# Keep five experts' split weights in SBUF instead of a DRAM round trip, with reordered piece conversion, expert loads and per-iteration issue order

A Trainium2 kernel in raw Bass, reviewed for correctness before it was run.

## The reference

~~~python
import numpy as np
import jax
import jax.numpy as jnp
def _softmax(x, axis=-1):
    return jax.nn.softmax(x, axis=axis)
def _gelu(x):
    return jax.nn.gelu(x, approximate=True)
def _silu(x):
    return jax.nn.silu(x)
def _sigmoid(x):
    return jax.nn.sigmoid(x)
def _layernorm(x, axis=-1, eps=1e-05):
    m = jnp.mean(x, axis=axis, keepdims=True)
    v = jnp.var(x, axis=axis, keepdims=True)
    return (x - m) / jnp.sqrt(v + eps)
def _scatter_add(tgt, idx, src, axis=0):
    return tgt.at[idx].add(src)
def _segment_sum(src, seg, n):
    return jax.ops.segment_sum(src, seg, n)
kernel_name = 'mk_adaln_ffn_d2_seqx_r4_a8d78d'
def setup_inputs(seed: int=0):
    np.random.seed(seed)
    _w = jnp.asarray
    def _rec_inputs():
        import jax
        import jax.numpy as jnp
        _rk = jax.random.key(seed)
        x = -7.109e-05 + 0.9999 * jax.random.normal(jax.random.fold_in(_rk, 1), (8, 512, 256), jnp.float32)
        _lenS = 512 - jax.random.randint(jax.random.fold_in(_rk, 7), (8,), 0, max(1, 512 // 4) + 1, jnp.int32)
        _lenS2 = 512 - jax.random.randint(jax.random.fold_in(_rk, 8), (8,), 0, max(1, 512 // 4) + 1, jnp.int32)
        itok_B_0_3 = jax.random.randint(jax.random.fold_in(_rk, 11), (8,), 0, 4, jnp.int32)
        itok_B_0_8 = jax.random.randint(jax.random.fold_in(_rk, 12), (8,), 0, 9, jnp.int32)
        return (x, itok_B_0_3, itok_B_0_8)
    x, itok_B_0_3, itok_B_0_8 = _rec_inputs()
    def _L0_cond_setup():
        import jax, jax.numpy as jnp
        import numpy as np
        D = 256
        RANK = 16
        ALPHA = 16.0
        SCALING = ALPHA / RANK
        N_LANG = 4
        B, S = (32, 512)
        key = jax.random.key(seed)
        k1, k2, k3, k4, k5 = jax.random.split(key, 5)
        x = jax.random.normal(k1, (B, S, D), dtype=jnp.float32)
        language_ids = jax.random.randint(k2, (B,), 0, N_LANG, dtype=jnp.int32)
        lora_A = jax.random.normal(k3, (N_LANG, RANK, D), dtype=jnp.float32) * 0.02
        lora_B = jax.random.normal(k4, (N_LANG, D, RANK), dtype=jnp.float32) * 0.02
        lang_embed = jax.random.normal(k5, (N_LANG, D), dtype=jnp.float32) * 0.02
        return {'x': x, 'language_ids': language_ids, 'lora_A': lora_A, 'lora_B': lora_B, 'lang_embed': lang_embed}
    _L0_cond_all = _L0_cond_setup()
    _L0_cond_in = {k: v for k, v in _L0_cond_all.items() if k in ('lora_A', 'lora_B', 'lang_embed')}
    del _L0_cond_all
    def _L0_ffn_setup():
        import jax, jax.numpy as jnp
        import numpy as np
        QMAX = 127.0
        def _ste_round(v):
            return v + jax.lax.stop_gradient(jnp.round(v) - v)
        def _act_fake_quant(x, clip_factor):
            scale = jax.nn.sigmoid(clip_factor) * jnp.max(jnp.abs(x)) / QMAX
            return jnp.clip(_ste_round(x / scale), -QMAX - 1.0, QMAX) * scale
        def _weight_fake_quant(w):
            scale = jnp.max(jnp.abs(w), axis=1, keepdims=True) / QMAX
            return jnp.clip(_ste_round(w / scale), -QMAX - 1.0, QMAX) * scale
        key = jax.random.key(seed)
        k1, k2, k3, k4 = jax.random.split(key, 4)
        B, S, H, I = (8, 2048, 256, 704)
        return {'x': jax.random.normal(k1, (B, S, H), dtype=jnp.float32), 'clip_x': jnp.full((1,), 4.0, dtype=jnp.float32), 'clip_down': jnp.full((1,), 4.0, dtype=jnp.float32), 'w_gate': jax.random.normal(k2, (I, H), dtype=jnp.float32) * 0.02, 'w_up': jax.random.normal(k3, (I, H), dtype=jnp.float32) * 0.02, 'w_down': jax.random.normal(k4, (H, I), dtype=jnp.float32) * 0.02}
    _L0_ffn_all = _L0_ffn_setup()
    _L0_ffn_in = {k: v for k, v in _L0_ffn_all.items() if k in ('clip_x', 'clip_down', 'w_gate', 'w_up', 'w_down')}
    del _L0_ffn_all
    def _L1_cond_setup():
        import jax, jax.numpy as jnp
        import numpy as np
        LN_EPS = 1e-05
        key = jax.random.key(seed)
        ks = jax.random.split(key, 8)
        B, S, H, A, L = (32, 512, 256, 64, 10)
        return {'hidden_states': jax.random.normal(ks[0], (B, S, H), dtype=jnp.float32), 'language_ids': jax.random.randint(ks[1], (B,), 0, L, dtype=jnp.int64), 'W1': jax.random.normal(ks[2], (L, H, A), dtype=jnp.float32) * (1.0 / np.sqrt(H)), 'b1': jnp.zeros((L, A), dtype=jnp.float32), 'W2': jax.random.normal(ks[3], (L, A, H), dtype=jnp.float32) * (1.0 / np.sqrt(A)), 'b2': jnp.zeros((L, H), dtype=jnp.float32), 'gamma': jnp.ones((L, H), dtype=jnp.float32), 'beta': jnp.zeros((L, H), dtype=jnp.float32)}
    _L1_cond_all = _L1_cond_setup()
    _L1_cond_in = {k: v for k, v in _L1_cond_all.items() if k in ('W1', 'b1', 'W2', 'b2', 'gamma', 'beta')}
    del _L1_cond_all
    def _L1_ffn_setup():
        import jax, jax.numpy as jnp
        import numpy as np
        NUM_EXPERTS_TOTAL = 9
        TOP_K = 2
        key = jax.random.key(seed)
        k0, k1, k2, k3, k4 = jax.random.split(key, 5)
        B, S, H, I = (2, 512, 256, 704)
        E = NUM_EXPERTS_TOTAL
        x = jax.random.normal(k0, (B, S, H), dtype=jnp.float32)
        Wr = jax.random.normal(k1, (H, E), dtype=jnp.float32) * 0.02
        Wg = jax.random.normal(k2, (E, H, I), dtype=jnp.float32) * 0.02
        Wu = jax.random.normal(k3, (E, H, I), dtype=jnp.float32) * 0.02
        Wd = jax.random.normal(k4, (E, I, H), dtype=jnp.float32) * 0.02
        return {'x': x, 'Wr': Wr, 'Wg': Wg, 'Wu': Wu, 'Wd': Wd}
    _L1_ffn_all = _L1_ffn_setup()
    _L1_ffn_in = {k: v for k, v in _L1_ffn_all.items() if k in ('Wr', 'Wg', 'Wu', 'Wd')}
    del _L1_ffn_all
    return {'x': x, 'itok_B_0_3': itok_B_0_3, 'itok_B_0_8': itok_B_0_8, 'L0_cond_lora_A': _L0_cond_in['lora_A'], 'L0_cond_lora_B': _L0_cond_in['lora_B'], 'L0_cond_lang_embed': _L0_cond_in['lang_embed'], 'L0_ffn_clip_x': _L0_ffn_in['clip_x'], 'L0_ffn_clip_down': _L0_ffn_in['clip_down'], 'L0_ffn_w_gate': _L0_ffn_in['w_gate'], 'L0_ffn_w_up': _L0_ffn_in['w_up'], 'L0_ffn_w_down': _L0_ffn_in['w_down'], 'L1_cond_W1': _L1_cond_in['W1'], 'L1_cond_b1': _L1_cond_in['b1'], 'L1_cond_W2': _L1_cond_in['W2'], 'L1_cond_b2': _L1_cond_in['b2'], 'L1_cond_gamma': _L1_cond_in['gamma'], 'L1_cond_beta': _L1_cond_in['beta'], 'L1_ffn_Wr': _L1_ffn_in['Wr'], 'L1_ffn_Wg': _L1_ffn_in['Wg'], 'L1_ffn_Wu': _L1_ffn_in['Wu'], 'L1_ffn_Wd': _L1_ffn_in['Wd']}
def reference(x, itok_B_0_3, itok_B_0_8, L0_cond_lora_A, L0_cond_lora_B, L0_cond_lang_embed, L0_ffn_clip_x, L0_ffn_clip_down, L0_ffn_w_gate, L0_ffn_w_up, L0_ffn_w_down, L1_cond_W1, L1_cond_b1, L1_cond_W2, L1_cond_b2, L1_cond_gamma, L1_cond_beta, L1_ffn_Wr, L1_ffn_Wg, L1_ffn_Wu, L1_ffn_Wd):
    import jax
    import jax.numpy as jnp
    def _L0_cond_ref(x, language_ids, lora_A, lora_B, lang_embed):
        import jax, jax.numpy as jnp
        import numpy as np
        D = 256
        RANK = 16
        ALPHA = 16.0
        SCALING = ALPHA / RANK
        N_LANG = 4
        B, S = (32, 512)
        A = lora_A[language_ids]
        Bm = lora_B[language_ids]
        emb = lang_embed[language_ids]
        t = jnp.einsum('bsd,brd->bsr', x, A)
        lora_out = jnp.einsum('bsr,bdr->bsd', t, Bm) * SCALING
        return lora_out + emb[:, None, :]
    def _L0_ffn_ref(x, clip_x, clip_down, w_gate, w_up, w_down):
        import jax, jax.numpy as jnp
        import numpy as np
        QMAX = 127.0
        def _ste_round(v):
            return v + jax.lax.stop_gradient(jnp.round(v) - v)
        def _act_fake_quant(x, clip_factor):
            scale = jax.nn.sigmoid(clip_factor) * jnp.max(jnp.abs(x)) / QMAX
            return jnp.clip(_ste_round(x / scale), -QMAX - 1.0, QMAX) * scale
        def _weight_fake_quant(w):
            scale = jnp.max(jnp.abs(w), axis=1, keepdims=True) / QMAX
            return jnp.clip(_ste_round(w / scale), -QMAX - 1.0, QMAX) * scale
        xq = _act_fake_quant(x, clip_x[0])
        gate = jnp.einsum('bsh,ih->bsi', xq, _weight_fake_quant(w_gate))
        up = jnp.einsum('bsh,ih->bsi', xq, _weight_fake_quant(w_up))
        h = _act_fake_quant(jax.nn.silu(gate) * up, clip_down[0])
        return jnp.einsum('bsi,hi->bsh', h, _weight_fake_quant(w_down))
    def _L1_cond_ref(hidden_states, language_ids, W1, b1, W2, b2, gamma, beta):
        import jax, jax.numpy as jnp
        import numpy as np
        LN_EPS = 1e-05
        w1 = W1[language_ids]
        w2 = W2[language_ids]
        h = jnp.einsum('bsh,bha->bsa', hidden_states, w1) + b1[language_ids][:, None, :]
        h = jax.nn.relu(h)
        adapted = jnp.einsum('bsa,bah->bsh', h, w2) + b2[language_ids][:, None, :]
        x = hidden_states + adapted
        mean = jnp.mean(x, axis=-1, keepdims=True)
        var = jnp.mean(jnp.square(x - mean), axis=-1, keepdims=True)
        normed = (x - mean) * jax.lax.rsqrt(var + LN_EPS)
        return normed * gamma[language_ids][:, None, :] + beta[language_ids][:, None, :]
    def _L1_ffn_ref(x, Wr, Wg, Wu, Wd):
        import jax, jax.numpy as jnp
        import numpy as np
        NUM_EXPERTS_TOTAL = 9
        TOP_K = 2
        B, S, H = x.shape
        E = NUM_EXPERTS_TOTAL
        T = B * S
        logits = jnp.einsum('bsh,he->bse', x, Wr)
        probs = jax.nn.softmax(logits, axis=-1)
        topk_w, topk_idx = jax.lax.top_k(probs, TOP_K)
        topk_w = topk_w / jnp.sum(topk_w, axis=-1, keepdims=True)
        xf = x.reshape(T, H)
        wf = topk_w.reshape(T, TOP_K)
        idxf = topk_idx.reshape(T, TOP_K)
        cw = jnp.zeros((T, E), dtype=x.dtype).at[jnp.arange(T)[:, None], idxf].add(wf)
        gate = jax.nn.silu(jnp.einsum('th,ehi->tei', xf, Wg))
        hidden = gate * jnp.einsum('th,ehi->tei', xf, Wu)
        out = jnp.einsum('tei,eih,te->th', hidden, Wd, cw)
        return out.reshape(B, S, H)
    x = x + _L0_ffn_ref(_L0_cond_ref(x, itok_B_0_3, L0_cond_lora_A, L0_cond_lora_B, L0_cond_lang_embed), L0_ffn_clip_x, L0_ffn_clip_down, L0_ffn_w_gate, L0_ffn_w_up, L0_ffn_w_down)
    x = x + _L1_ffn_ref(_L1_cond_ref(x, itok_B_0_8, L1_cond_W1, L1_cond_b1, L1_cond_W2, L1_cond_b2, L1_cond_gamma, L1_cond_beta), L1_ffn_Wr, L1_ffn_Wg, L1_ffn_Wu, L1_ffn_Wd)
    return x
_drawn_inputs = setup_inputs
def setup_inputs(seed=0):
    import zlib
    import numpy as np
    out = dict(_drawn_inputs(seed))
    spreads = {'L1_cond_b1': (0.0, 2.0),
     'L1_cond_b2': (0.0, 2.0),
     'L1_cond_gamma': (1.0, 0.6),
     'L1_cond_beta': (0.0, 2.0)}
    factors = {'L0_cond_lora_A': 8.0,
     'L0_cond_lora_B': 8.0,
     'L0_cond_lang_embed': 8.0,
     'L0_ffn_w_gate': 8.0,
     'L0_ffn_w_up': 8.0,
     'L0_ffn_w_down': 8.0,
     'L1_cond_W1': 27.208,
     'L1_cond_W2': 24.544,
     'L1_ffn_Wr': 23.944,
     'L1_ffn_Wg': 21.336,
     'L1_ffn_Wu': 8.0,
     'L1_ffn_Wd': 8.0}
    for name, (base, spread) in spreads.items():
        noise = np.random.default_rng([zlib.crc32(name.encode()), seed]).standard_normal(out[name].shape)
        drawn = base * np.exp(spread * noise) if base else spread * noise
        out[name] = jnp.asarray(drawn.astype(out[name].dtype))
    for name, factor in factors.items():
        out[name] = (out[name] * factor).astype(out[name].dtype)
    return out
~~~

## The kernel before

This version passed the check below.

Parts that the change does not touch are left out, as marked.

~~~python
from contextlib import ExitStack
import concourse.bass as bass
from concourse import mybir
P = 128
T = 4096
H = 256
I = 704
NB = 8
E = 9
REG = T + P
TILES = T * 2 // P + E - 1
DUMMY = E * REG
ROWS = DUMMY + P
PAY = 260
EW = 4 * I + 6 * H
MAGIC = 12582912.0
ALU = mybir.AluOpType
ACT = mybir.ActivationFunctionType
F32 = mybir.dt.float32
BF16 = mybir.dt.bfloat16
I32 = mybir.dt.int32
F16 = mybir.dt.float16
AX = mybir.AxisListType.X
AXY = mybir.AxisListType.XY
RMAX = bass.bass_isa.ReduceOp.max
CW = [P] * 5 + [I - 5 * P]
PW = [2 * I, 2 * I, 6 * H]
EXPO = 0x7F800000
SLOT = 6 * H
class Queues:
# ... lines 31 to 35 left out
    def wait(self, eng, marks):
        for name, value in marks:
            if self.seen[eng].get(name, 0) < value:
                self.seen[eng][name] = value
                s = self.sems[name]
                self.lists[eng].append(lambda e, s=s, v=value: e.wait_ge(s, v))
    def put(self, eng, name, waits, build, by=1):
        self.wait(eng, [w for w in waits if w is not None])
        if name is None:
            self.lists[eng].append(build)
            return None
        if name not in self.sems:
            self.sems[name] = self.ctx.enter_context(self.nc.semaphore("s_" + name))
            self.count[name] = 0
        self.count[name] += by
        s = self.sems[name]
        self.lists[eng].append(lambda e: build(e).then_inc(s, by))
        return (name, self.count[name])
    def dma(self, eng, name, waits, build):
        return self.put(eng, name, waits, build, 16)
def build_program(nc, x, xT, id0, id1, loraA, loraB, emb, clips, wg, wu, wd, W1, b1, W2, b2, gam, bet,
                  Wr, Wg, Wu, Wd, out):
    ctx = ExitStack()
    with ctx:
        q = Queues(nc, ctx)
        put, dma = q.put, q.dma
        Ws = nc.dram_tensor("halves", (E, P, EW), F32, kind="Internal").ap()
        Xs = nc.dram_tensor("rows", (ROWS, PAY), F32, kind="Internal").ap()
        big = ctx.enter_context(nc.sbuf_tensor("big", [P, E * EW], F32))
        small = ctx.enter_context(nc.sbuf_tensor("small", [P, 14000], F32))
        ps = ctx.enter_context(nc.psum_tensor("ps", [P, 8, 512], F32))
        psf = ps[:, :, :].rearrange("p a b -> p (a b)")
        bigf = big[:, :]
        bigh = bigf.bitcast(F16)
        def carve(base, at, shape, dt=F32):
            n = 1
            for s in shape:
# ... lines 73 to 92 left out
        RB = carve(small, a, [E])
# ... lines 94 to 110 left out
        SD = carve(small, a, [H])
# ... lines 112 to 121 left out
        AT = carve(small, a, [NB, 32])
        BT = carve(small, a, [NB, H])
# ... lines 124 to 152 left out
        R = [carve(small, a, [4, E]) for _ in range(9)]
        RC = [carve(small, a, [4]) for _ in range(12)]
        OH = carve(small, a, [2, 36], BF16)
# ... lines 156 to 158 left out
        GE = carve(small, a, [TILES, E])
        GA = carve(small, a, [TILES, E])
# ... lines 161 to 163 left out
        U = [carve(small, a, [TILES]) for _ in range(3)]
# ... lines 165 to 176 left out
        hc = [carve(small, a, [4]) for _ in range(4)]
        identh = carve(small, a, [P], F16)
        assert a[0] <= 14000, a
        hB = bigf[:, 0:8 * 3072].rearrange("p (b c n) -> p b c n", b=8, c=6)
        cT = bigf[:, 8 * 3072:8 * 3072 + 8192].rearrange("p (b c) -> p b c", b=8)
        stage = bigf[:, 8 * EW:8 * EW + 4352]
        stg = stage[:, 0:1536].rearrange("p (c n) -> p c n", c=6)
        stu = stage[:, 1536:3072].rearrange("p (c n) -> p c n", c=6)
        std = bigf[:, 32768:32768 + 1408].rearrange("p (c n) -> p c n", c=2)
        qg = stage[:, 3072:3072 + 768].bitcast(BF16).rearrange("p (c n) -> p c n", c=6)
        qd = stage[:, 0:704].bitcast(BF16).rearrange("p (c n) -> p c n", c=2)
        k0 = put("pool", "const", [], lambda e: e.memset(ident, 0.0))
        put("pool", "const", [], lambda e: e.memset(tri, 0.0))
        put("pool", "const", [], lambda e: e.memset(onesb, 1.0))
        put("pool", "const", [], lambda e: e.memset(onesf, 1.0))
        put("pool", "const", [], lambda e: e.memset(mhalf, -0.5))
        k0 = put("pool", "const", [], lambda e: e.memset(padT, 0.0))
        put("pool", "const", [k0], lambda e: e.affine_select(out=ident, in_=ident, compare_op=ALU.not_equal,
            fill=1.0, base=0, pattern=[[-1, P]], channel_multiplier=1))
        put("pool", "const", [], lambda e: e.affine_select(out=tri, in_=tri, compare_op=ALU.is_ge,
            fill=1.0, base=0, pattern=[[-1, P]], channel_multiplier=1))
        put("pool", "const", [], lambda e: e.iota(D4, [[0, 4], [-1, E]], base=E, channel_multiplier=0,
            allow_small_or_imprecise_dtypes=True))
        put("pool", "const", [], lambda e: e.iota(RB, [[REG, E]], base=0, channel_multiplier=0,
            allow_small_or_imprecise_dtypes=True))
        put("pool", "const", [], lambda e: e.iota(base, [[REG, E]], base=0, channel_multiplier=0,
            allow_small_or_imprecise_dtypes=True))
        put("pool", "const", [], lambda e: e.iota(io72, [[1, TILES]], base=0, channel_multiplier=0,
            allow_small_or_imprecise_dtypes=True))
        put("pool", "const", [], lambda e: e.iota(pcol, [[0, 1]], base=0, channel_multiplier=1,
            allow_small_or_imprecise_dtypes=True))
        k0 = put("pool", "const", [k0], lambda e: e.iota(padT[:, 259:260].bitcast(I32), [[0, 1]], base=T,
                 channel_multiplier=1))
        kid = put("pool", "const", [k0], lambda e: e.tensor_copy(identb, ident))
        for z in (wgT, wuT):
            kz = put("dve", "edge", [], lambda e, z=z: e.memset(z[:, :, I:6 * P], 0.0))
        put("dve", "edge", [], lambda e: e.memset(stg[64:128, 5, :], 1.0))
        kedge = put("dve", "edge", [], lambda e: e.memset(stu[64:128, 5, :], 1.0))
        pieces = [(e_, j) for e_ in range(E) for j in range(3)]
        EARLY = 12
        hl, stored = {}, {}
        def slot_in(n):
            o = n * SLOT if n < EARLY else 8 * 3072 + ((n - EARLY) % 3) * SLOT
            return bigf[:, o:o + PW[pieces[n][1]]]
        def slot_out(n):
            o = (EARLY + n % 4) * SLOT if n < EARLY else 8 * EW + ((n - EARLY) % 2) * SLOT
            return bigf[:, o:o + PW[pieces[n][1]]]
        def half_load(n, waits):
            e_, j = pieces[n]
            v, nm = slot_in(n), f"hl{n % 6}"
            waits = [*waits, hl.get(("hi", n - 6)), hl.get(("lo", n - 6))]
            if j < 2:
                hl["in", n] = dma("sp", nm, waits, lambda e: e.dma_start(v, (Wg, Wu)[j][e_]))
            else:
                v3 = v.rearrange("p (c n) -> p c n", c=6)
                dma("sp", nm, waits, lambda e: e.dma_start(v3[:, 0:5, :], Wd[e_, 0:640].rearrange("(c p) n -> p c n", p=P)))
                for r in range(2):
                    hl["in", n] = dma("sp", nm, [], lambda e, r=r: e.dma_start(v3[64 * r:64 * r + 64, 5, :], Wd[e_, 640:704]))
        def half_sum(n, waits):
            v = slot_in(n)
            junk = slot_out(n).bitcast(F16)[:, 0:PW[pieces[n][1]]]
            m = put("act", "hsum", [hl["in", n], stored.get(n - (4 if n < EARLY else 2)), *waits], lambda e: e.activation(
                junk, v, ACT.Abs, accum_out=wsum[:, n:n + 1]))
            m = put("pool", "htop", [m], lambda e: e.partition_all_reduce(wtop[:, n:n + 1], wsum[:, n:n + 1], P, RMAX))
            hl["top", n] = m
        def pow2(name, waits, top, un, scl):
            m = put("dve", name, waits, lambda e: e.tensor_scalar(un.bitcast(I32), top.bitcast(I32), EXPO, None, ALU.bitwise_and))
            m = put("dve", name, [m], lambda e: e.tensor_scalar(un, un, 2.0 ** -100, 2.0 ** -14, ALU.max, ALU.mult))
            return put("dve", name, [m], lambda e: e.reciprocal(scl, un))
        def half_scale(n):
            hl["sc", n] = pow2("hsc", [hl["top", n]], wtop[:, n:n + 1], wun[:, n:n + 1], wsc[:, n:n + 1])
        def half_hi(n):
            w = PW[pieces[n][1]]
            hl["hi", n] = put("act", "hhi", [hl["sc", n]], lambda e: e.activation(
                slot_out(n).bitcast(F16)[:, 0:w], slot_in(n), ACT.Copy, scale=wsc[:, n:n + 1]))
        def half_lo(n):
            e_, j = pieces[n]
            w = PW[j]
            v, o = slot_in(n), slot_out(n).bitcast(F16)
            hi, lo = o[:, 0:w], o[:, w:2 * w]
            hl["lo", n] = m = put("dve", "hlo", [hl["hi", n]], lambda e: e.scalar_tensor_tensor(
                lo, v, wsc[:, n:n + 1], hi, ALU.mult, ALU.subtract))
            if j == 2:
                m = put("dve", "hlo", [m], lambda e: e.tensor_copy(lo[64:128, 5 * H:6 * H], hi[64:128, 5 * H:6 * H]))
            ov = slot_out(n).rearrange("p (a n) -> p a n", a=2)
            dv = Ws[e_].rearrange("p (a n) -> p a n", a=2)[:, :, j * I:j * I + w // 2]
            stored[n] = dma("sp", f"hst{n % 4 if n < EARLY else 4 + n % 2}", [m], lambda e: e.dma_start(dv, ov))
        dma("sp", "ids", [], lambda e: e.dma_start(ids[0:1, 0:8], id0))
        lid = dma("sp", "ids", [], lambda e: e.dma_start(ids[0:1, 8:16], id1))
        def load_w(name, dst, src):
            dma("sp", name, [], lambda e: e.dma_start(dst[:, 0:5, :], src[0:640].rearrange("(c p) h -> p c h", p=P)))
            return dma("sp", name, [], lambda e: e.dma_start(dst[0:64, 5, :], src[640:704]))
        lg = load_w("wg", stg, wg)
        lu = load_w("wu", stu, wu)
        lx = []
        cdone = [None] * NB
        tdone = [None] * NB
        def load_x(b, waits):
            lx.append(dma("sp", f"xin{b % 2}", waits, lambda e: e.dma_start(
                xin[:, b % 2], xT[:, :, 512 * b:512 * b + 512].rearrange("c p n -> p c n"))))
        load_x(0, [])
        load_x(1, [])
        ld = dma("sp", "wd", [], lambda e: e.dma_start(std, wd.rearrange("(c p) i -> p c i", p=P)))
        dma("sp", "clip", [], lambda e: e.dma_start(cl[:, 0:1], clips[0].partition_broadcast(P)))
        lcl = dma("sp", "clip", [], lambda e: e.dma_start(cl[:, 1:2], clips[1].partition_broadcast(P)))
        for n in range(3):
            half_load(n, [])
        lp = []
        for b in range(NB):
            def three(e, b=b):
# ... lines 287 to 289 left out
                e.dma_start(BT[0:16, b:b + 1, :], loraB[bass.ds(v, 1)].rearrange("a r d -> r a d")).then_inc(s, 16)
                return e.dma_start(embS[:, b:b + 1, :], emb[bass.ds(v, 1)].rearrange("a p k -> p a k"))
            if "lora" not in q.sems:
                q.sems["lora"] = ctx.enter_context(nc.semaphore("s_lora"))
                q.count["lora"] = 0
            q.count["lora"] += 32
            m = dma("sp", "lora", [lid], three)
            lp.append(m)
        lora = lp[-1]
        for n in range(3, 6):
            half_load(n, [])
        lwr = dma("sp", "wr", [], lambda e: e.dma_start(WrS, Wr))
        lpad = dma("sp", "pad", [k0], lambda e: e.dma_start(out[T:T + P, :], padT[:, 0:H]))
        lpad = dma("sp", "pad", [k0], lambda e: e.dma_start(Xs[DUMMY:DUMMY + P, :], padT))
        def quant_w(j, st, n, qb, landed, free):
            m = put("dve", "wq", [landed, kedge], lambda e: e.tensor_reduce(swg[:, j, 0:n], st, AX, ALU.max,
                                                                            apply_absolute_value=True))
# ... lines 307 to 352 left out
        for i in range(NB + 2):
# ... lines 354 to 378 left out
            if 1 <= i <= NB:
# ... lines 380 to 389 left out
                kmx = put("dve", "mx", [cdone[b]], lambda e, b=b: e.tensor_reduce(
                    mx[:, b:b + 1], cT[:, b, :], AX, ALU.max, apply_absolute_value=True))
        def scale(col, parts, mark, n):
            m = put("dve", "sc", [mark], lambda e: e.tensor_reduce(sc[:, col:col + 1], parts, AX, ALU.max))
            m = put("pool", "par", [m], lambda e: e.partition_all_reduce(sc[:, col + 1:col + 2], sc[:, col:col + 1], P, RMAX))
# ... lines 395 to 401 left out
        S = 16
# ... lines 403 to 406 left out
        def load_l1(b):
# ... lines 408 to 417 left out
            if name not in q.sems:
                q.sems[name] = ctx.enter_context(nc.semaphore("s_" + name))
# ... lines 420 to 433 left out
        def quant_x(b):
            m = put("act", "xm", [kx, cdone[b]], lambda e: e.activation(cT[:, b, :], cT[:, b, :], ACT.Copy, bias=MAGIC,
                                                                       scale=sc[:, 1:2]))
            m = put("dve", "xq", [m, gu_use.get(b - 2)], lambda e: e.tensor_scalar(
                xq[:, b % 2, :], cT[:, b, :], MAGIC + 127.0, MAGIC, ALU.min, ALU.subtract))
            xqd[b] = put("dve", "xq", [m], lambda e: e.tensor_scalar(xq[:, b % 2, :], xq[:, b % 2, :], -128.0, None,
                                                                     ALU.max))
        quant_x(0)
        n = 0
        for b in range(NB):
            for c in range(6):
                w, s = P, n % 4
                first = [kz, *halved, cdone[NB - 1], ev, ksd, tdone[NB - 1], xqd[b]]
                for j, wT in enumerate((wgT, wuT)):
                    for k in range(2):
                        m = put("pe", "gu", [*first, (sil if j == 0 else freeu).get(n - 4)],
                                lambda e, j=j, k=k, wT=wT, w=w, s=s, b=b, c=c: e.matmul(
                                    ps[0:w, 4 * j + s, :], wT[:, k, P * c:P * c + w],
                                    xq[:, b % 2, 512 * k:512 * k + 512], start=(k == 0), stop=(k == 1)))
                gu_use[b] = m
                sil[n] = put("act", "sil", [m, kcs, prod.get(n - 4)], lambda e, w=w, s=s, c=c: e.activation(
                    sgb[0:w, s, :], ps[0:w, s, :], ACT.Silu, scale=cs[0:w, 0, c:c + 1]))
                if c in (0, 2, 4):
                    freeu[n] = k = put("act", "ub", [m, kcs, prod.get(n - 4)], lambda e, s=s, c=c, n_=n // 2: e.activation(
                        ub[:, n_ % 2, :], ps[:, 4 + s, :], ACT.Copy, scale=cs[:, 1, c:c + 1]))
                    prod[n] = put("pool", "prodp", [k, sil[n]], lambda e, s=s, c=c, b=b, n_=n // 2: e.tensor_tensor(
                        hB[:, b, c, :], ub[:, n_ % 2, :], sgb[:, s, :], ALU.mult))
                    pooled = prod[n]
                else:
                    freeu[n] = prod[n] = put("dve", "prod", [sil[n], m, kedge], lambda e, w=w, s=s, c=c, b=b: e.scalar_tensor_tensor(
                        hB[0:w, b, c, :], ps[0:w, 4 + s, :], cs[0:w, 1, c:c + 1], sgb[0:w, s, :], ALU.mult, ALU.mult))
                n += 1
                if c == 1 and b + 1 < NB:
                    quant_x(b + 1)
            khm = put("dve", "hmx", [prod[n - 1], pooled], lambda e, b=b: e.tensor_reduce(hmx[:, b:b + 1], hB[:, b], AXY, ALU.max,
                                                                                 apply_absolute_value=True))
        kh = scale(2, hmx, khm, 1)
        ksd = put("dve", "dg", [kh, ksd], lambda e: e.tensor_scalar(SD, SD, sc[:, 2:3], None, ALU.mult))
        l0 = [kh, gu_use[NB - 1], sil[n - 1]]
        wload = []
        freed = {}
        def load_expert(e_, waits):
            o = e_ * EW
            wload.append(dma("sp", f"ew{e_}", [*waits, *(stored[3 * e_ + j] for j in range(3))],
                             lambda e: e.dma_start(bigf[:, o:o + EW], Ws[e_])))
        def st_hy(s):
            v = hB[:, s // 2, :, 256 * (s % 2):256 * (s % 2) + 256]
            tk["hy", s] = put("act", "hy", [kh], lambda e: e.activation(v, v, ACT.Copy, bias=MAGIC, scale=sc[:, 3:4]))
        def st_hq(s):
            v = hB[:, s // 2, :, 256 * (s % 2):256 * (s % 2) + 256]
            m = put("dve", "hq", [mk("hy", s), mk("pd", s - 2), *l0], lambda e: e.tensor_scalar(
                hq[:, s % 2], v, MAGIC + 127.0, MAGIC, ALU.min, ALU.subtract))
            tk["hq", s] = put("dve", "hq", [m], lambda e: e.tensor_scalar(
                hq[:, s % 2], hq[:, s % 2], -128.0, None, ALU.max))
        def st_down(s):
            for t in range(2):
                for c in range(6):
                    w = CW[c]
                    tk["pd", s] = put("pe", "pd", [*l0, mk("hq", s), mk("x1", s - 2)], lambda e, t=t, c=c, w=w: e.matmul(
                        ps[:, s % 2, 256 * t:256 * t + 256], hq[0:w, s % 2, c, P * t:P * t + P], wdT[0:w, c, :],
                        start=(c == 0), stop=(c == 5)))
        def st_free(s):
            if s % 2 == 0:
                return
            for e_ in range(5):
                if min(-(-(e_ + 1) * EW // 3072), 8) == s // 2 + 1 and e_ < 4:
                    load_expert(e_, [mk("hq", s), ev, xqd[NB - 1]])
        def st_x1(s):
            v = x1[:, s % 3, :]
            m = put("dve", "x1", [mk("pd", s), ksd, mk("y", s - 3), mk("xst", s - 3)], lambda e: e.tensor_tensor(
                v.rearrange("p (t n) -> p t n", t=2), ps[:, s % 2, :].rearrange("p (t n) -> p t n", t=2),
                SD.rearrange("p (a n) -> p a n", a=1).to_broadcast([P, 2, H]), ALU.mult))
            tk["x1", s] = put("dve", "x1", [m, mk("xk", s)], lambda e: e.tensor_tensor(v, v, xk[:, s % 2, :], ALU.add))
        def st_xst(s):
            v = x1[:, s % 3, :]
            tk["xst", s] = dma("sp", f"xst{s % 3}", [tk["x1", s]], lambda e: e.dma_start(
                out[256 * s:256 * s + 256, :].rearrange("(t p) n -> p t n", p=P), v.rearrange("p (t n) -> p t n", t=2)))
        def st_px(s):
            for t in range(2):
                for k in range(2):
                    m = put("pe", "px", [tk["x1", s], mk("x1T", s - 1)], lambda e, t=t, k=k: e.transpose(
                        ps[:, 2, 256 * k + P * t:256 * k + P * t + P], x1[:, s % 3, 256 * t + P * k:256 * t + P * k + P], ident))
            tk["px", s] = m
        def st_x1T(s):
            tk["x1T", s] = put("act", "x1T", [mk("px", s), mk("hd", s - 2)], lambda e: e.activation(x1T[:, s % 2, :], ps[:, 2, :], ACT.Copy))
        def st_hd(s):
            b = s // 2
            for k in range(2):
                tk["hd", s] = put("pe", "hd", [mk("x1T", s), mk("par", b), mk("relu", s - 1)], lambda e, k=k: e.matmul(
                    ps[0:64, 3, 0:256], W1S[:, b % 3, 64 * k:64 * k + 64], x1T[:, s % 2, 256 * k:256 * k + 256],
                    start=(k == 0), stop=(k == 1)))
        def st_relu(s):
            b = s // 2
            tk["relu", s] = put("act", "relu", [tk["hd", s], mk("par", b), mk("ad", s - 2)], lambda e: e.activation(
                hT1[0:64, s % 2, :], ps[0:64, 3, 0:256], ACT.Relu, bias=b1S[0:64, b % 3, :]))
        def st_ad(s):
            b = s // 2
            for t in range(2):
                tk["ad", s] = put("pe", "ad", [tk["relu", s], kone, mk("par", b), mk("y", s - 1)], lambda e, t=t: e.matmul(
                    ps[:, 4, 256 * t:256 * t + 256], hT1[0:65, s % 2, P * t:P * t + P], W2S[0:65, b % 3, :],
                    start=True, stop=True))
# ... lines 535 to 580 left out
        def bc(v):
            return v.rearrange("p (t a) -> p t a", a=1).to_broadcast([P, 4, E])
        def tt(name, waits, o, i0, i1, op):
            return put("dve", name, waits, lambda e: e.tensor_tensor(o, i0, i1, op))
        def red(name, waits, o, i0, op):
            return put("dve", name, waits, lambda e: e.tensor_reduce(o, i0, AX, op))
        def st_route(b):
            Lg, Eq, oh1, L2, oh2, dl, ex, pr, pos = R[0:9]
            m1, k1, m2, k2, Z, rz, p1, p2, ws, rws = RC[0:10]
# ... lines 590 to 609 left out
        def st_rank(b):
            put("pe", "rk", [tk["oh", b], mk("pos", b - 1)], lambda e: e.matmul(ps[:, 7, 0:36], tri, OH[:, b % 2, :], start=True, stop=True))
            tk["rk", b] = put("pe", "rk", [], lambda e: e.matmul(ps[:, 7, 64:100], onesb, OH[:, b % 2, :], start=True, stop=True))
        def st_route2(b):
            Lg, Eq, oh1, L2, oh2, dl, ex, pr, pos = R[0:9]
            m1, k1, m2, k2, Z, rz, p1, p2, ws, rws = RC[0:10]
# ... lines 616 to 625 left out
            pv = pay[b % 3]
            tt("rt", [m, mk("sc", b - 3)], pv[:, :, 256], p1, rws, ALU.mult)
            m = tt("rt", [], pv[:, :, 257], p2, rws, ALU.mult)
            for t in range(4):
# ... lines 630 to 633 left out
            mb = tt("rt", [m], dl, pos, oh2, ALU.mult)
            ma = red("rt", [ma], pv[:, :, 258], Eq, ALU.add)
            mb = red("rt", [mb], RC[10], dl, ALU.add)
            put("dve", "rt", [ma, mk("sc", b - 3)], lambda e: e.tensor_copy(posI[b % 3][:, 0, :], pv[:, :, 258]))
            tk["route", b] = put("dve", "rt", [mb], lambda e: e.tensor_copy(posI[b % 3][:, 1, :], RC[10]))
        def st_scatter(b, half):
            for t in range(2 * half, 2 * half + 2):
                for k in range(2):
                    tk["sc", b] = dma("pool", f"sc{b % 3}", [tk["route", b], tk["beta", 2 * b + 1]], lambda e, t=t, k=k:
                        e.indirect_dma_start(out=Xs[:, :], out_offset=bass.IndirectOffsetOnAxis(
                            ap=posI[b % 3][:, k, t:t + 1], axis=0), in_=pay[b % 3][:, t, :], in_offset=None))
        for i in range(S + 11):
            def at(lag, f):
                if 0 <= i - lag < S:
                    f(i - lag)
            n = EARLY + i
            rb, odd = divmod(i - 8, 2)
            if EARLY <= n - 2 < 27:
                half_scale(n - 2)
                half_hi(n - 2)
            at(5, st_nrm)
            at(4, st_ln)
            if odd and 0 <= rb < NB:
                st_route2(rb)
            at(1, st_hq)
            at(2, st_x1)
            if EARLY <= n - 2 < 27:
                half_lo(n - 2)
            if not odd and 0 <= rb < NB:
                st_route(rb)
            at(5, st_aff)
            sb, half = divmod(i - 9, 2)
            if 0 <= sb < NB:
                st_scatter(sb, half)
            at(3, st_hd)
            at(6, st_pl)
            at(3, st_relu)
            at(6, st_lnT)
            at(1, st_down)
            at(2, st_px)
            at(2, st_x1T)
            at(0, st_hy)
            if EARLY <= n - 1 < 27:
                half_sum(n - 1, [])
            at(3, st_ad)
            at(6, st_logit)
            if not odd and 0 <= rb < NB:
                st_rank(rb)
            if 2 <= i < S:
                load_xk(i)
            at(2, st_xst)
            at(2, st_free)
            n = EARLY + i
            if n < 27:
                half_load(n, [hl.get(("hi", n - 3)), hl.get(("lo", n - 3)), *l0, ev, xqd[NB - 1]])
            for lag, e_, done in ((1, 4, "s"), (2, 6, "a"), (3, 5, "a"), (3, 8, "b")):
                if i == S + lag:
                    load_expert(e_, [mk("hq", S - 1), *([] if done == "s" else [hl["lo", 26]]),
                                     *([stored[26], stored[25]] if done == "b" else [])])
            if i == S + 4:
                load_expert(7, [tk["y", S - 1], tk["xst", S - 1], tk["pd", S - 1], tk["x1", S - 1]])
            b = (i - 5) // 2 + 3
            if i >= 6 and i % 2 == 0 and 3 <= b < NB:
                load_l1(b)
        last = NB - 1
        cond_done = [tk["route", last], tk["lg", S - 1], tk["rk", last], tk["ex", last], tk["lnT", S - 1],
                     tk["beta", S - 1], tk["ad", S - 1]]
        cnt, nt, cum, A9, one9, tmp = tt9
        e72, r72, _ = t72
        m = tt("tb", cond_done, cnt, base, RB, ALU.subtract)
        mI = put("dve", "tb", [], lambda e: e.tensor_copy(baseI, base))
        m1_ = put("dve", "tb", [], lambda e: e.memset(one9, 1.0))
        m = put("dve", "tb", [m], lambda e: e.tensor_scalar(tmp, cnt, 1.0 / 128, 127.0 / 256, ALU.mult, ALU.add))
        m = put("dve", "tb", [m], lambda e: e.tensor_scalar(nt, tmp, MAGIC, MAGIC, ALU.add, ALU.subtract))
        ma = put("dve", "tb", [m], lambda e: e.tensor_scalar(A9, nt, -128.0, float(REG), ALU.mult, ALU.add))
        m = put("dve", "tb", [m, m1_], lambda e: e.tensor_tensor_scan(cum, one9, nt, 0.0, ALU.mult, ALU.add))
# ... lines 710 to 715 left out
        mr = red("tb", [mr], r72, GA, ALU.add)
        me = put("dve", "tb", [me], lambda e: e.tensor_scalar(e72, e72, float(E - 1), float(2 * EW), ALU.min, ALU.mult))
        me = put("dve", "tb", [me], lambda e: e.tensor_copy(offI, e72))
        mr = put("dve", "tb", [mr], lambda e: e.scalar_tensor_tensor(r72, io72, 128.0, r72, ALU.mult, ALU.add))
        mr = put("dve", "tb", [mr], lambda e: e.tensor_scalar(rowF, r72, float(DUMMY), None, ALU.min))
        ms = put("dve", "tb", [mr], lambda e: e.tensor_scalar(slotF, rowF, pcol, None, ALU.add))
        tab = put("dve", "tb", [mr], lambda e: e.tensor_copy(rowI, rowF))
        for e_ in range(E):
            def padded(e, e_=e_):
                v = e.value_load(baseI[0:1, e_:e_ + 1], min_val=0, max_val=DUMMY - P)
                return e.dma_start(Xs[bass.ds(v, P), :], padT)
            lpad = dma("sp", "pad", [mI], padded)
        mg = me
        put("dve", "tu", [me], lambda e: e.tensor_scalar(GA[:, :, 0:1], GE[:, :, 0:1], -1.0, 1.0, ALU.mult, ALU.add))
        mg = tt("tu", [], GA[:, :, 1:E], GE[:, :, 0:E - 1], GE[:, :, 1:E], ALU.subtract)
        mg = put("dve", "tu", [mg], lambda e: e.tensor_copy(GA[:, :, E - 1], GE[:, :, E - 2]))
        w3 = wun.rearrange("p (n j) -> p j n", j=3)
# ... lines 733 to 738 left out
        def load_rows(t):
            def rows(e):
                v = e.value_load(rowI[0:1, t:t + 1], min_val=0, max_val=DUMMY)
                return e.dma_start(xs[t % 9], Xs[bass.ds(v, P), :])
            tk["xs", t] = dma("sp", f"xs{t % 9}", [tab, *rows_ready, mk("add", t - 9)], rows)
        def x_bound(t):
            tk["xa", t] = put("act", "xa", [mk("xs", t), mk("xp", t - 3), mk("xc", t - 6)], lambda e: e.activation(
                xh[t % 3][:, 0, :], xs[t % 9][:, 0:H], ACT.Abs, accum_out=xc[t % 6][:, 0:1]))
        def x_scale(t):
            c = xc[t % 6]
            tk["xsc", t] = pow2("xsc", [mk("xa", t), mk("sg", t - 6), mk("hid", t - 6)], c[:, 0:1], c[:, 1:2], c[:, 2:3])
            put("dve", "xc", [tk["xsc", t], mg], lambda e: e.tensor_scalar(c[:, 3:4], c[:, 1:2], U[0][:, t:t + 1], None, ALU.mult))
            tk["xc", t] = put("dve", "xc", [], lambda e: e.tensor_scalar(c[:, 4:5], c[:, 1:2], U[1][:, t:t + 1], None, ALU.mult))
        def x_hi(t):
            tk["xhi", t] = put("act", "xhi", [mk("xsc", t)], lambda e: e.activation(
                xh[t % 3][:, 0, :], xs[t % 9][:, 0:H], ACT.Copy, scale=xc[t % 6][:, 2:3]))
        def x_lo(t):
            tk["xlo", t] = put("dve", "xlo", [mk("xhi", t), mk("xp", t - 3)], lambda e: e.scalar_tensor_tensor(
                xh[t % 3][:, 1, :], xs[t % 9][:, 0:H], xc[t % 6][:, 2:3], xh[t % 3][:, 0, :], ALU.mult, ALU.subtract))
        psx = ps[:, 6, :].bitcast(F16)
        psh = psf[:, 2048:3072].bitcast(F16)
        def turn_rows(t):
            for k in range(4):
                tk["xp", t] = put("pe", "xp", [mk("xlo", t), mk("xhi", t), kidh, mk("xsT", t - 1)], lambda e, k=k: e.transpose(
                    psx[:, P * k:P * k + P], xh[t % 3][:, k // 2, P * (k % 2):P * (k % 2) + P], identh))
        def evac_rows(t):
            tk["xsT", t] = put("dve", "xsT", [mk("xp", t), mk("up", t - 2)], lambda e: e.tensor_copy(
                xsT[t % 2], psx[:, 0:4 * P].rearrange("p (k n) -> p k n", k=4)))
        off = {}
        def proj(t, j, free):
            def first(e):
                off[t] = e.value_load(offI[0:1, t:t + 1], min_val=0, max_val=(E - 1) * 2 * EW)
            if j == 0:
                put("pe", None, [tab], first)
            for h in range(2):
                for n, (k, xp, wp) in enumerate([(k, *c) for k in range(2) for c in ((0, 0), (0, 1), (1, 0))]):
                    m = put("pe", ("gate", "up")[j], [tk["xsT", t], free, *wload], lambda e, h=h, k=k, xp=xp, wp=wp, n=n: e.matmul(
                        ps[:, 2 * j + h, 0:352], xsT[t % 2][:, 2 * xp + k, :],
                        bigh[:, bass.ds(off[t] + wp * EW + (2 * j + k) * I + 352 * h, 352)], start=(n == 0), stop=(n == 5)))
            tk[("gate", "up")[j], t] = m
        def silu(t):
            tk["sg", t] = put("act", "sg", [tk["gate", t], mk("xc", t), mk("hid", t - 2)], lambda e: e.activation(
                sgE[t % 2].rearrange("p (a n) -> p a n", a=2), ps[:, 0:2, 0:352], ACT.Silu, scale=xc[t % 6][:, 3:4]))
        def times(t):
            tk["hid", t] = put("dve", "hid", [mk("sg", t), mk("up", t), mk("hhi", t - 2), mk("hlo", t - 2)],
                               lambda e: e.scalar_tensor_tensor(
                hid[t % 2].rearrange("p (a n) -> p a n", a=2), ps[:, 2:4, 0:352], xc[t % 6][:, 4:5],
                sgE[t % 2].rearrange("p (a n) -> p a n", a=2), ALU.mult, ALU.mult))
        def h_bound(t):
            tk["ha", t] = put("act", "ha", [mk("hid", t), mk("hp", t - 2), mk("yw", t - 4)], lambda e: e.activation(
                hh[t % 2][:, 0:I], hid[t % 2], ACT.Abs, accum_out=hc[t % 4][:, 0:1]))
        def h_scale(t):
            c = hc[t % 4]
            tk["hsc2", t] = pow2("hsc2", [mk("ha", t), mk("yw", t - 4)], c[:, 0:1], c[:, 1:2], c[:, 2:3])
        def h_hi(t):
            tk["hhi", t] = put("act", "hhi2", [mk("hsc2", t)], lambda e: e.activation(
                hh[t % 2][:, 0:I], hid[t % 2], ACT.Copy, scale=hc[t % 4][:, 2:3]))
        def h_lo(t):
            for o, a_, b_ in ((I, 5 * P, I), (6 * P, 0, 5 * P)):
                tk["hlo", t] = put("dve", "hlo2", [mk("hhi", t), mk("hp", t - 2)], lambda e, o=o, a_=a_, b_=b_: e.scalar_tensor_tensor(
                    hh[t % 2][:, o:o + b_ - a_], hid[t % 2][:, a_:b_], hc[t % 4][:, 2:3], hh[t % 2][:, a_:b_],
                    ALU.mult, ALU.subtract))
        def turn_hid(t):
            for c in range(11):
                tk["hp", t] = put("pe", "hp", [mk("hhi", t), mk("hlo", t), mk("hTa", t - 1), mk("hTb", t - 1)], lambda e, c=c: e.transpose(
                    psh[:, P * c:P * c + P], hh[t % 2][:, P * c:P * c + P], identh))
        def evac_hid_a(t):
            tk["hTa", t] = put("act", "hTa", [mk("hp", t), mk("dn", t - 2), mg], lambda e: e.activation(
                hTE[t % 2][:, 0:8, :], psh[:, 0:1024].rearrange("p (c n) -> p c n", c=8), ACT.Copy))
        def evac_hid_b(t):
            tk["hTb", t] = put("dve", "hTb", [mk("hp", t), mk("dn", t - 2), mg], lambda e: e.tensor_copy(
# ... lines 810 to 840 left out
        for t in range(TILES + 2):
            def on(lag, f):
                if 0 <= t - lag < TILES:
                    f(t - lag)
# ... lines 845 to 864 left out
            on(-5, load_rows)
        q.wait("sp", [tk["add", TILES - 1], *out_ready])
        block = ctx.enter_context(nc.Block())
        @block.sync
# ... lines 869 to 887 left out
def kernel(x, itok_B_0_3, itok_B_0_8, L0_cond_lora_A, L0_cond_lora_B, L0_cond_lang_embed, L0_ffn_clip_x,
# ... lines 889 to 926 left out
    for name, a in ins.items():
        a = np.ascontiguousarray(a)
        arrays["in_" + name] = a
        aps[name] = nc.dram_tensor("in_" + name, a.shape, mb.dt.from_np(a.dtype), kind="ExternalInput").ap()
    out = nc.dram_tensor("out_0", (4096 + 128, 256), mb.dt.float32, kind="ExternalOutput").ap()
# ... lines 932 to 936 left out
~~~

## The change

The fp16 hi/lo halves of experts 8, 0, 1, 2 and 3 are now written straight to their final place in `big`, as each part of `hB` is consumed. Only experts 4 to 7, converted early, still go through the DRAM scratch `Ws`. This removes fifteen stores and the reloads of five experts. The issue order inside the layer loop is rearranged so that critical-path work precedes the conversions, and the remaining expert loads start as soon as their regions are free.

~~~diff
--- before.py
+++ after.py
@@ -211,17 +211,27 @@
         for z in (wgT, wuT):
             kz = put("dve", "edge", [], lambda e, z=z: e.memset(z[:, :, I:6 * P], 0.0))
         put("dve", "edge", [], lambda e: e.memset(stg[64:128, 5, :], 1.0))
         kedge = put("dve", "edge", [], lambda e: e.memset(stu[64:128, 5, :], 1.0))
-        pieces = [(e_, j) for e_ in range(E) for j in range(3)]
+        pieces = [(e_, j) for e_ in (4, 5, 6, 7, 8, 0, 1, 2, 3) for j in range(3)]
         EARLY = 12
         hl, stored = {}, {}
         def slot_in(n):
             o = n * SLOT if n < EARLY else 8 * 3072 + ((n - EARLY) % 3) * SLOT
             return bigf[:, o:o + PW[pieces[n][1]]]
-        def slot_out(n):
-            o = (EARLY + n % 4) * SLOT if n < EARLY else 8 * EW + ((n - EARLY) % 2) * SLOT
-            return bigf[:, o:o + PW[pieces[n][1]]]
+        def col(v, n):
+            c = 3 * pieces[n][0] + pieces[n][1]
+            return v[:, c:c + 1]
+        def halves_out(n):
+            e_, j = pieces[n]
+            w = PW[j] // 2
+            if n < EARLY:
+                o = (EARLY + n % 4) * SLOT
+                hi, lo = bigf[:, o:o + w], bigf[:, o + w:o + 2 * w]
+            else:
+                o = e_ * EW + j * I
+                hi, lo = bigf[:, o:o + w], bigf[:, o + EW // 2:o + EW // 2 + w]
+            return hi.bitcast(F16), lo.bitcast(F16)
         def half_load(n, waits):
             e_, j = pieces[n]
             v, nm = slot_in(n), f"hl{n % 6}"
             waits = [*waits, hl.get(("hi", n - 6)), hl.get(("lo", n - 6))]
@@ -233,35 +243,38 @@
                 for r in range(2):
                     hl["in", n] = dma("sp", nm, [], lambda e, r=r: e.dma_start(v3[64 * r:64 * r + 64, 5, :], Wd[e_, 640:704]))
         def half_sum(n, waits):
             v = slot_in(n)
-            junk = slot_out(n).bitcast(F16)[:, 0:PW[pieces[n][1]]]
-            m = put("act", "hsum", [hl["in", n], stored.get(n - (4 if n < EARLY else 2)), *waits], lambda e: e.activation(
-                junk, v, ACT.Abs, accum_out=wsum[:, n:n + 1]))
-            m = put("pool", "htop", [m], lambda e: e.partition_all_reduce(wtop[:, n:n + 1], wsum[:, n:n + 1], P, RMAX))
+            w = PW[pieces[n][1]]
+            o = 7 * EW - 768
+            junk = halves_out(n)[0] if n < EARLY else bigf[:, o:o + w // 2].bitcast(F16)
+            m = put("act", "hsum", [hl["in", n], stored.get(n - 4) if n < EARLY else None, *waits], lambda e: e.activation(
+                junk, v, ACT.Abs, accum_out=col(wsum, n)))
+            m = put("pool", "htop", [m], lambda e: e.partition_all_reduce(col(wtop, n), col(wsum, n), P, RMAX))
             hl["top", n] = m
         def pow2(name, waits, top, un, scl):
             m = put("dve", name, waits, lambda e: e.tensor_scalar(un.bitcast(I32), top.bitcast(I32), EXPO, None, ALU.bitwise_and))
             m = put("dve", name, [m], lambda e: e.tensor_scalar(un, un, 2.0 ** -100, 2.0 ** -14, ALU.max, ALU.mult))
             return put("dve", name, [m], lambda e: e.reciprocal(scl, un))
         def half_scale(n):
-            hl["sc", n] = pow2("hsc", [hl["top", n]], wtop[:, n:n + 1], wun[:, n:n + 1], wsc[:, n:n + 1])
-        def half_hi(n):
-            w = PW[pieces[n][1]]
-            hl["hi", n] = put("act", "hhi", [hl["sc", n]], lambda e: e.activation(
-                slot_out(n).bitcast(F16)[:, 0:w], slot_in(n), ACT.Copy, scale=wsc[:, n:n + 1]))
+            hl["sc", n] = pow2("hsc", [hl["top", n]], col(wtop, n), col(wun, n), col(wsc, n))
+        def half_hi(n, waits=()):
+            hl["hi", n] = put("act", "hhi", [hl["sc", n], *waits], lambda e: e.activation(
+                halves_out(n)[0], slot_in(n), ACT.Copy, scale=col(wsc, n)))
         def half_lo(n):
             e_, j = pieces[n]
             w = PW[j]
-            v, o = slot_in(n), slot_out(n).bitcast(F16)
-            hi, lo = o[:, 0:w], o[:, w:2 * w]
+            hi, lo = halves_out(n)
             hl["lo", n] = m = put("dve", "hlo", [hl["hi", n]], lambda e: e.scalar_tensor_tensor(
-                lo, v, wsc[:, n:n + 1], hi, ALU.mult, ALU.subtract))
+                lo, slot_in(n), col(wsc, n), hi, ALU.mult, ALU.subtract))
             if j == 2:
-                m = put("dve", "hlo", [m], lambda e: e.tensor_copy(lo[64:128, 5 * H:6 * H], hi[64:128, 5 * H:6 * H]))
-            ov = slot_out(n).rearrange("p (a n) -> p a n", a=2)
+                hl["lo", n] = m = put("dve", "hlo", [m], lambda e: e.tensor_copy(lo[64:128, 5 * H:6 * H], hi[64:128, 5 * H:6 * H]))
+            if n >= EARLY:
+                return
+            o = (EARLY + n % 4) * SLOT
+            ov = bigf[:, o:o + w].rearrange("p (a n) -> p a n", a=2)
             dv = Ws[e_].rearrange("p (a n) -> p a n", a=2)[:, :, j * I:j * I + w // 2]
-            stored[n] = dma("sp", f"hst{n % 4 if n < EARLY else 4 + n % 2}", [m], lambda e: e.dma_start(dv, ov))
+            stored[n] = dma("sp", f"hst{n % 4}", [m], lambda e: e.dma_start(dv, ov))
         dma("sp", "ids", [], lambda e: e.dma_start(ids[0:1, 0:8], id0))
         lid = dma("sp", "ids", [], lambda e: e.dma_start(ids[0:1, 8:16], id1))
         def load_w(name, dst, src):
             dma("sp", name, [], lambda e: e.dma_start(dst[:, 0:5, :], src[0:640].rearrange("(c p) h -> p c h", p=P)))
@@ -470,13 +483,15 @@
         kh = scale(2, hmx, khm, 1)
         ksd = put("dve", "dg", [kh, ksd], lambda e: e.tensor_scalar(SD, SD, sc[:, 2:3], None, ALU.mult))
         l0 = [kh, gu_use[NB - 1], sil[n - 1]]
         wload = []
-        freed = {}
-        def load_expert(e_, waits):
-            o = e_ * EW
-            wload.append(dma("sp", f"ew{e_}", [*waits, *(stored[3 * e_ + j] for j in range(3))],
-                             lambda e: e.dma_start(bigf[:, o:o + EW], Ws[e_])))
+        def load_expert(e_, a, z, waits):
+            at_ = pieces.index((e_, 0))
+            wload.append(dma("sp", f"ew{len(wload)}", [*waits, *(stored[at_ + j] for j in range(3))],
+                             lambda e: e.dma_start(bigf[:, e_ * EW + a:e_ * EW + z], Ws[e_][:, a:z])))
+        def zone_free(n):
+            e_, j = pieces[n]
+            return None if e_ == 8 else mk("hq", 2 * ((e_ * EW + EW // 2 + j * I + PW[j] // 2 - 1) // 3072) + 1)
         def st_hy(s):
             v = hB[:, s // 2, :, 256 * (s % 2):256 * (s % 2) + 256]
             tk["hy", s] = put("act", "hy", [kh], lambda e: e.activation(v, v, ACT.Copy, bias=MAGIC, scale=sc[:, 3:4]))
         def st_hq(s):
@@ -491,14 +506,8 @@
                     w = CW[c]
                     tk["pd", s] = put("pe", "pd", [*l0, mk("hq", s), mk("x1", s - 2)], lambda e, t=t, c=c, w=w: e.matmul(
                         ps[:, s % 2, 256 * t:256 * t + 256], hq[0:w, s % 2, c, P * t:P * t + P], wdT[0:w, c, :],
                         start=(c == 0), stop=(c == 5)))
-        def st_free(s):
-            if s % 2 == 0:
-                return
-            for e_ in range(5):
-                if min(-(-(e_ + 1) * EW // 3072), 8) == s // 2 + 1 and e_ < 4:
-                    load_expert(e_, [mk("hq", s), ev, xqd[NB - 1]])
         def st_x1(s):
             v = x1[:, s % 3, :]
             m = put("dve", "x1", [mk("pd", s), ksd, mk("y", s - 3), mk("xst", s - 3)], lambda e: e.tensor_tensor(
                 v.rearrange("p (t n) -> p t n", t=2), ps[:, s % 2, :].rearrange("p (t n) -> p t n", t=2),
@@ -645,54 +654,53 @@
         for i in range(S + 11):
             def at(lag, f):
                 if 0 <= i - lag < S:
                     f(i - lag)
-            n = EARLY + i
+            def piece(lag, f, *more):
+                if 0 <= i - lag < 27 - EARLY:
+                    f(EARLY + i - lag, *more)
             rb, odd = divmod(i - 8, 2)
-            if EARLY <= n - 2 < 27:
-                half_scale(n - 2)
-                half_hi(n - 2)
+            at(1, st_hq)
+            at(2, st_x1)
             at(5, st_nrm)
             at(4, st_ln)
-            if odd and 0 <= rb < NB:
-                st_route2(rb)
-            at(1, st_hq)
-            at(2, st_x1)
-            if EARLY <= n - 2 < 27:
-                half_lo(n - 2)
-            if not odd and 0 <= rb < NB:
-                st_route(rb)
+            piece(3, half_lo)
+            piece(2, half_scale)
+            if 0 <= rb < NB:
+                (st_route2 if odd else st_route)(rb)
             at(5, st_aff)
             sb, half = divmod(i - 9, 2)
             if 0 <= sb < NB:
                 st_scatter(sb, half)
             at(3, st_hd)
             at(6, st_pl)
+            at(1, st_down)
+            at(2, st_px)
             at(3, st_relu)
             at(6, st_lnT)
-            at(1, st_down)
-            at(2, st_px)
+            at(0, st_hy)
             at(2, st_x1T)
-            at(0, st_hy)
-            if EARLY <= n - 1 < 27:
-                half_sum(n - 1, [])
+            piece(1, half_sum, [])
+            if 0 <= i - 2 < 27 - EARLY:
+                half_hi(EARLY + i - 2, [zone_free(EARLY + i - 2)])
             at(3, st_ad)
             at(6, st_logit)
             if not odd and 0 <= rb < NB:
                 st_rank(rb)
             if 2 <= i < S:
                 load_xk(i)
             at(2, st_xst)
-            at(2, st_free)
-            n = EARLY + i
-            if n < 27:
-                half_load(n, [hl.get(("hi", n - 3)), hl.get(("lo", n - 3)), *l0, ev, xqd[NB - 1]])
-            for lag, e_, done in ((1, 4, "s"), (2, 6, "a"), (3, 5, "a"), (3, 8, "b")):
-                if i == S + lag:
-                    load_expert(e_, [mk("hq", S - 1), *([] if done == "s" else [hl["lo", 26]]),
-                                     *([stored[26], stored[25]] if done == "b" else [])])
+            piece(0, half_load, [hl.get(("hi", EARLY + i - 3)), hl.get(("lo", EARLY + i - 3)), *l0, ev, xqd[NB - 1]])
+            if i == S - 1:
+                load_expert(4, 0, 4096, [mk("hq", 13)])
+            if i == S + 1:
+                load_expert(4, 4096, EW, [mk("hq", S - 1)])
+            if i == S + 2:
+                load_expert(5, 0, EW, [mk("hq", S - 1), hl["lo", 26]])
             if i == S + 4:
-                load_expert(7, [tk["y", S - 1], tk["xst", S - 1], tk["pd", S - 1], tk["x1", S - 1]])
+                load_expert(6, 0, EW, [hl["lo", 26]])
+            if i == S + 5:
+                load_expert(7, 0, EW, [tk["y", S - 1], tk["xst", S - 1], tk["pd", S - 1], tk["x1", S - 1]])
             b = (i - 5) // 2 + 3
             if i >= 6 and i % 2 == 0 and 3 <= b < NB:
                 load_l1(b)
         last = NB - 1
@@ -771,9 +779,9 @@
             if j == 0:
                 put("pe", None, [tab], first)
             for h in range(2):
                 for n, (k, xp, wp) in enumerate([(k, *c) for k in range(2) for c in ((0, 0), (0, 1), (1, 0))]):
-                    m = put("pe", ("gate", "up")[j], [tk["xsT", t], free, *wload], lambda e, h=h, k=k, xp=xp, wp=wp, n=n: e.matmul(
+                    m = put("pe", ("gate", "up")[j], [tk["xsT", t], free, *wload, hl["hi", 26], hl["lo", 26]], lambda e, h=h, k=k, xp=xp, wp=wp, n=n: e.matmul(
                         ps[:, 2 * j + h, 0:352], xsT[t % 2][:, 2 * xp + k, :],
                         bigh[:, bass.ds(off[t] + wp * EW + (2 * j + k) * I + 352 * h, 352)], start=(n == 0), stop=(n == 5)))
             tk[("gate", "up")[j], t] = m
         def silu(t):
~~~

## The check

The check is the build for the chip, then a run in the instruction-level simulator with its race detector on. The run must end, and the outputs must be finite and agree with the reference within bounds. The ways it can end:

A. it passes
B. a data race: two accesses to the same memory (SBUF, PSUM or DRAM) that nothing orders, a PSUM bank conflict among them
C. a semaphore race: a wait that different increments can meet, or an increment or clear that is not ordered with a wait and can change what the wait sees
D. deadlock or hang: instructions wait on each other for ever, whether the build finds the cycle, the simulator stops, or the run times out
E. NaN or inf turns up in an output or on the way
F. wrong values: finite, but they differ from the reference by more than the check allows
G. a read of memory that was never written or still holds another tile's data, or an access out of bounds
H. the build refuses the kernel: no space, an operand or instruction that the hardware rules do not allow, or a check of the builder such as low-precision accumulation
I. the chip stops the program with an error

## The review, before the run

**Piece order and columns.** `pieces` now runs 4,5,6,7,8,0,1,2,3, so n = 0..11 are exactly experts 4..7. `load_expert` is called only for those, and `pieces.index((e_, 0))` gives 0, 3, 6, 9, whose `stored` entries exist. `col` indexes by `3 * expert + j`, so the later view `wun.rearrange("p (n j) -> p j n", j=3)` still sees expert order.

**Layout.** EW is 4352 and EW/2 is 2176.
- In f32 words, hi occupies 0..704, 704..1408 and 1408..2176. Lo is the same plus 2176, ending at 4352.
- `proj` reads lo at `+ wp * EW` in fp16 units, which is 2176 words. This agrees.
- Early pieces keep hi and lo adjacent in their slot, and the store rearranges as before.

**Zones against `hB`.** Blocks are 3072 words.
- The last lo word is 2879, 3583, 4351 for expert 0, giving `hq` 1, 3, 3.
- Expert 1 gives 5, 5, 5 and expert 2 gives 7, 7, 9 (12287 and 13055).
- Expert 3 gives 11, 11, 11.
- Each mark is issued before its `half_hi`: n=15 at i=5 needs `hq` 1 from i=2, and n=23 at i=13 needs `hq` 9 from i=10. So `mk` finds each mark.
- Lo waits on hi, so the DVE write is ordered too.
- Expert 8 has `zone_free` None. Its old stage data is retired through `l0`, `ev` and `xqd[NB-1]`, which its load waits on.

**Expert loads.**
- Expert 4's first part is 17408..21504, ending exactly at block 6, so `hq` 13 suffices. The remaining 256 words wait for `hq` 15.
- Expert 5 (21760..26112) covers the end of `hB` and input slot 0. It waits for `hq` 15 and lo 26.
- Expert 6 (26112..30464) covers slots 1 and 2 and the junk area. Lo 26 follows hi 26, which follows sum 26.
- Lo 26 is issued at i=17, before the use at i=18.
- Expert 7 keeps its waits.

**Consumers.** `proj` waits on `*wload, hl["hi", 26], hl["lo", 26]`. `hhi` and `hlo` are monotone, so this covers all fifteen late pieces. `hl["lo", n]` now includes the edge copy for j=2.

**Semaphores.** `ew0`..`ew4` are each used once. `hst` keeps its four-slot guard. `hl{n % 6}` still waits for hi and lo of n-6.

**Reordering and deadlock.**
- `st_hd` precedes `st_relu`, and `st_pl` precedes `st_lnT`.
- `st_x1` now precedes `st_nrm` and `st_ln`. Its `y(s-3)` still comes from an earlier iteration: `st_ad(s)` waits `y(s-1)`, which implies a lag of 4.
- ACT's hi of piece 10+i waits on DVE in iteration i, and DVE waits on Pool from i-1. The input load waits on lo in the same iteration. There is no cycle.

**Least trusted place.** Late `half_sum` uses a single junk area, `o = 7 * EW - 768`, 29696..30464.
- It clears the input slots (which end at 29184) and expert 7, and nobody reads it.
- `half_sum(n+1)` is now issued before `half_hi(n)`, so, at least until `st_route` starts, no semaphore stands between two successive junk writes.
- The load of n+1 waits only for hi and lo of n-2, which, except for n = 13, covers sum n-1 but not sum n.
- Both writers are ScalarE, a strict FIFO engine, and the output is discarded, so queue order makes this benign. The Trainium skill's VectorE page reports same-engine trouble for read-after-write, which this is not.
- If the race detector demands a semaphore for write-after-write on one engine, this is where it fires. The surrounding code does guard such cases, for example the `[m]` before the edge copy in `half_lo`.

**Numerics and build.** The arithmetic per piece is unchanged. No buffer is added, and there are fewer semaphores. Left-out code could still name `slot_out`, but that is unlikely.

Chances: A 0.54, B 0.32, C 0.02, D 0.03, E 0.01, F 0.03, G 0.02, H 0.03, I 0.00.

Forecast: A

## The result

The version failed with a data race.

~~~text
RaceCondition: Single-core race (core 0)
WRITE(big) without proper synchronization with prior op WRITE(big) which is Activation instruction #132, but this WRITE is only synchronized with Activation instructions through #131.
Prior Instruction I-20490 : ACT Activation wait:S[s_hl0]>=48 out=[dt.float16@big_set+59392:[[78336, 128], [1, 1408]], dt.float32@small_set+2291:[[14000, 128], [1, 1]]] in=[dt.float32@big_set+24576:[[39168, 128], [1, 1408]], 0, 1, 0] func=ActivationFunctionType.Abs  update:S[s_hsum]++1
Current Instruction I-20495 : ACT Activation wait:S[s_hl1]>=48 out=[dt.float16@big_set+59392:[[78336, 128], [1, 1408]], dt.float32@small_set+2292:[[14000, 128], [1, 1]]] in=[dt.float32@big_set+26112:[[39168, 128], [1, 1408]], 0, 1, 0] func=ActivationFunctionType.Abs  update:S[s_hsum]++1
~~~

## The repair

A later version passed the same check. Against the failing version:

~~~diff
--- before.py
+++ after.py
@@ -241,20 +241,21 @@
                 v3 = v.rearrange("p (c n) -> p c n", c=6)
                 dma("sp", nm, waits, lambda e: e.dma_start(v3[:, 0:5, :], Wd[e_, 0:640].rearrange("(c p) n -> p c n", p=P)))
                 for r in range(2):
                     hl["in", n] = dma("sp", nm, [], lambda e, r=r: e.dma_start(v3[64 * r:64 * r + 64, 5, :], Wd[e_, 640:704]))
         def half_sum(n, waits):
             v = slot_in(n)
             w = PW[pieces[n][1]]
             o = 7 * EW - 768
             junk = halves_out(n)[0] if n < EARLY else bigf[:, o:o + w // 2].bitcast(F16)
-            m = put("act", "hsum", [hl["in", n], stored.get(n - 4) if n < EARLY else None, *waits], lambda e: e.activation(
+            m = put("act", "hsum", [hl["in", n], stored.get(n - 4) if n < EARLY else hl["sum", n - 1], *waits], lambda e: e.activation(
                 junk, v, ACT.Abs, accum_out=col(wsum, n)))
+            hl["sum", n] = m
             m = put("pool", "htop", [m], lambda e: e.partition_all_reduce(col(wtop, n), col(wsum, n), P, RMAX))
             hl["top", n] = m
         def pow2(name, waits, top, un, scl):
             m = put("dve", name, waits, lambda e: e.tensor_scalar(un.bitcast(I32), top.bitcast(I32), EXPO, None, ALU.bitwise_and))
             m = put("dve", name, [m], lambda e: e.tensor_scalar(un, un, 2.0 ** -100, 2.0 ** -14, ALU.max, ALU.mult))
             return put("dve", name, [m], lambda e: e.reciprocal(scl, un))
         def half_scale(n):
             hl["sc", n] = pow2("hsc", [hl["top", n]], col(wtop, n), col(wun, n), col(wsc, n))
         def half_hi(n, waits=()):
~~~

## Why

The fault is a scratch area that two successive late sums on ScalarE write with no semaphore ordering one after the other. In the changed `half_sum`, every late piece sends its discarded Abs result to the same place: `o = 7 * EW - 768` and `junk = halves_out(n)[0] if n < EARLY else bigf[:, o:o + w // 2].bitcast(F16)`. The wait that used to guard reuse is gone for those pieces: `stored.get(n - 4) if n < EARLY else None`.

**Matching the message.**
- The output offset 59392 counts fp16 elements, so it is word 29696. That equals 7 * 4352 - 768.
- The prior instruction reads word 24576 = 8 * 3072, the first late input slot, and waits `s_hl0` >= 48. Pieces 0, 6 and 12 each make one load on `hl0`, 16 apiece, so this is the sum of piece 12.
- The current instruction reads 26112 = 24576 + 1536 and waits `s_hl1` >= 48, which by the same count is piece 13.
- The two accumulator columns, 2291 and 2292, differ. Only the junk output overlaps.

**Why nothing orders them.** Piece 12 is summed at i = 1 and piece 13 at i = 2. At i = 1 the loop gives ScalarE `st_hy(1)` and then the sum of piece 12. At i = 2 it gives `st_hy(2)`, `st_x1T(0)`, the sum of piece 13, and only then `half_hi(12)`.

The first ScalarE wait that implies the sum of piece 12 is `hl["sc", 12]`, reached through `htop`, and it sits on `half_hi(12)`, after the second write. The load of piece 13 waits on hi and lo of piece 10, which is older than the sum of piece 12. The message says ScalarE is known complete only through #131 while the prior write is #132. By the loop order #131 would be `st_hy(1)`, known through `hq(1)`, `x1(0)`, `px(0)` and `x1T(0)`; the message does not name it.

**Why the version before was clean.** It placed the junk in `slot_out(n)`, which alternates between two places for late pieces, and waited for `stored[n - 2]`. From piece 14 on, that store follows lo, hi and the sum of the piece that last used the place. The old loop also issued `half_hi(n - 2)` before `half_sum(n - 1)`, so ScalarE had already waited past the previous sum. The change removed the alternation, the wait and that order together.

**The repair.** `stored.get(n - 4) if n < EARLY else hl["sum", n - 1]` makes each late sum wait for the completion of the one before, and `hl["sum", n] = m` records the mark. `hsum` rises once per completed sum, in order, so the wait covers every earlier writer of the area. Recording early pieces as well gives piece 12 its `hl["sum", 11]`. The repair has no other lines.

It truly orders the two writes. No result was at stake, though, because nothing reads the area before `load_expert(6, ...)` overwrites it after lo 26.

**Not settled.** The tool reports one pair. By the printed code the sums of pieces 13 and 14 share the pattern. Later pairs may too, but parts of the loop are left out and the run stopped at the first pair. Putting `half_hi` back before `half_sum`, or giving the junk alternate places with a wait, might also have served (not run).

## On a chip

No harm is likely on a chip: both writes leave bytes that nothing reads before expert 6's load replaces them, so their order cannot reach the output. This rests on the code, and on the Trainium skill's account in "ScalarE activation tables: per-element evaluation and per-set limits" that the accumulator sums the fp32 results themselves rather than the stored ones.

## The review in hindsight

The review found the exact place. It noted that "no semaphore stands between two successive junk writes" and that the next load "covers sum n-1 but not sum n", both correct for the reported pair, yet it gave B only 0.32 and forecast A.

The step that misled the forecast is "Both writers are ScalarE, a strict FIFO engine, and the output is discarded, so queue order makes this benign." That is sound about the output, but the forecast also needed the race detector to accept program order on one engine or to ignore writes to unread bytes, a doubt the review itself raised. For a data race the check asks whether something orders the two accesses.

The code argued against that assumption. The review itself quoted the `[m]` before the edge copy in `half_lo`, an ordering of two VectorE writes to the same bytes. The pool `affine_select` on `ident` likewise waits `k0` after the pool memset. The removed `stored.get(n - (4 if n < EARLY else 2))` was the guard for this same junk output. Code that waits for its own engine before it rewrites bytes is a sign that the wait may be required.

## What to carry to other kernels

A throwaway output is still a write: when only the accumulator of an instruction is wanted, give the main output its own ordering like any other buffer. When a change collapses rotating scratch into one area, drops a reuse wait or reorders the queue, find for each pair of successive writers outside TensorE the wait or explicit drain that implies the first has completed. Being on one in-order engine did not satisfy the race detector here, and harmlessness of the data did not matter to it.
